# A change to a kernel

A Trainium2 kernel in Tile. Each change is traced through the code before it is run; then its result is given, and at the end why.

## The inputs

From the reference program:

~~~python
kernel_name = 'mk_macaron_d4_jaxref_r8_d9d932'
~~~

The reference program's inputs, by name, type and shape:

~~~text
L0_attn_x: float32 [4, 512, 128]
L0_attn_qkv_w: float32 [384, 128]
L0_attn_qkv_b: float32 [384]
L0_attn_proj_w: float32 [128, 128]
L0_attn_proj_b: float32 [128]
L0_attn_rel_pos_emb: float32 [255, 128]
L0_ffn_gate_w: float32 [8, 128]
L0_ffn_w1: float32 [8, 128, 512]
L0_ffn_b1: float32 [8, 512]
L0_ffn_w2: float32 [8, 512, 128]
L0_ffn_b2: float32 [8, 128]
L1_attn_Wq1: float32 [64, 128]
L1_attn_Wk1: float32 [64, 128]
L1_attn_Wq2: float32 [128, 128]
L1_attn_Wk2: float32 [128, 128]
L1_attn_Wv: float32 [128, 128]
L1_attn_Wo: float32 [128, 128]
L1_attn_bo: float32 [128]
L1_ffn_gate_weight: float32 [8, 128]
L1_ffn_w_gate: float32 [8, 64, 128]
L1_ffn_w_up: float32 [8, 64, 128]
L1_ffn_w_down: float32 [8, 128, 64]
L1_ffn_ws_gate: float32 [128, 128]
L1_ffn_ws_up: float32 [128, 128]
L1_ffn_ws_down: float32 [128, 128]
L2_attn_W_in: float32 [128, 256]
L2_attn_b_in: float32 [256]
L2_attn_W_out: float32 [128, 128]
L2_attn_b_out: float32 [128]
L2_ffn_w_gate: float32 [8, 128]
L2_ffn_w_in: float32 [8, 512, 128]
L2_ffn_w_out: float32 [8, 128, 512]
L3_attn_ln_gamma: float32 [128]
L3_attn_ln_beta: float32 [128]
L3_attn_W_qkv: float32 [384, 128]
L3_attn_b_qkv: float32 [384]
L3_attn_W_out: float32 [128, 128]
L3_attn_b_out: float32 [128]
L3_ffn_wg: float32 [128, 8]
L3_ffn_w1: float32 [8, 128, 512]
L3_ffn_b1: float32 [8, 512]
L3_ffn_w2: float32 [8, 512, 128]
L3_ffn_b2: float32 [8, 128]
~~~

## The kernel

This version passes the check below. Parts that the changes do not touch are left out, as marked.

~~~python
from contextlib import ExitStack
import concourse.bass as bass
import concourse.tile as tile
from concourse import mybir
from concourse.ap import dram_disjoint_views
from concourse.masks import make_identity
from concourse._compat import with_exitstack
FP = mybir.dt.float32
I32 = mybir.dt.int32
AF = mybir.ActivationFunctionType
ALU = mybir.AluOpType
AX = mybir.AxisListType
PSUM = bass.MemoryType.PSUM
DRAM = bass.MemoryType.DRAM
P = 128
D = 128
NB, S = 4, 512
T = NB * S
NT = S // P
TILES = NB * NT
E = 8
NH = 16
HD = 8
NG = 4
# ... lines 25 to 30 stand in the diff
R1, R2 = 4, 8
NEG = -1.0e30
HUGE = 3.0e38
EPS = 1e-5
@with_exitstack
def kernel_body(ctx: ExitStack, tc: tile.TileContext, a: dict, out: bass.AP):
    nc = tc.nc
    cpool = ctx.enter_context(tc.tile_pool(name="const", bufs=1))
    wpool = ctx.enter_context(tc.tile_pool(name="weights", bufs=1))
    work = ctx.enter_context(tc.tile_pool(name="work", bufs=2))
    small = ctx.enter_context(tc.tile_pool(name="small", bufs=4))
    stage = ctx.enter_context(tc.tile_pool(name="stage", bufs=5))
    dram = ctx.enter_context(tc.tile_pool(name="dram", bufs=1, space=DRAM))
    psum = ctx.enter_context(tc.tile_pool(name="psum", bufs=8, space=PSUM))
    def const(shape, name, dtype=FP):
        return cpool.tile(shape, dtype, name=name, tag=name)
    def bank(name):
        return psum.tile([P, 512], FP, name=name, tag="bank", bufs=8)
    def pair(name):
        return [bank(f"{name}_{u}") for u in range(2)]
    x_view = a["L0_attn_x"].rearrange("b (t p) d -> b p t d", p=P)
    out_view = out.rearrange("b (t p) d -> b p t d", p=P)
    xs = [const([P, NT, D], f"x{b}") for b in range(NB)]
    for b in range(NB):
        nc.sync.dma_start(xs[b], x_view[b])
    ident = const([P, P], "ident")
    make_identity(nc, ident)
    zeros = const([P, P], "zeros")
    nc.gpsimd.memset(zeros, 0.0)
    ones = const([P, P], "ones")
    nc.gpsimd.memset(ones, 1.0)
    flip = const([P, P], "flip")
    nc.gpsimd.affine_select(
        out=flip, in_=ones, pattern=[[1, P]], compare_op=ALU.is_equal, fill=0.0, base=-(P - 1), channel_multiplier=1
    )
    before = const([P, P], "before")
# ... lines 67 to 81 left out
    e_id = const([P, E], "e_id")
    nc.vector.tensor_copy(e_id, e_int)
    e_rank = const([P, E], "e_rank")
    nc.vector.tensor_scalar(e_rank, e_id, -1.0, float(E), ALU.mult, ALU.add)
    tok_int = const([P, 2 * TILES], "tok_int", I32)
# ... lines 87 to 100 stand in the diff
        nc.sync.dma_start(t, ap)
        return t
    def load_row(ap, name, tag=None):
# ... lines 104 to 107 left out
    def copy(dst, src):
        n_copies[0] += 1
        if n_copies[0] % 2:
            nc.vector.tensor_copy(dst, src)
        else:
            nc.scalar.copy(dst, src)
    def load_T(ap, rows, cols, name, tag=None):
        dst = pools["w"].tile([cols, rows], FP, name=name, tag=tag or name)
        m = min(rows, P)
        k = rows // m
        raw = stage.tile([m, k, cols], FP, name=f"raw_{name}", tag="raw")
        nc.sync.dma_start(raw, ap.rearrange("(k m) c -> m k c", m=m))
        ps = bank(f"ps_{name}")
        for i in range(k):
            nc.tensor.transpose(ps[:cols, i * m : (i + 1) * m], raw[:, i, :], ident[:m, :m])
        copy(dst, ps[:cols, :rows])
        return dst
    def norm(src, dst, tag):
        st = small.tile([P, NT, 6], FP, name=f"st_{tag}", tag="bn_st")
        mv = small.tile([P, NT, 2], FP, name=f"mv_{tag}", tag="bn_mv")
        rs = small.tile([P, NT], FP, name=f"rs_{tag}", tag="bn_rs")
        rstd = small.tile([P, NT], FP, name=f"rstd_{tag}", tag="bn_rstd")
        for t in range(NT):
            nc.vector.bn_stats(st[:, t, :], src[:, t, :])
            nc.vector.bn_aggr(mv[:, t, :], st[:, t, :])
        nc.vector.tensor_scalar(rs, mv[:, :, 1], EPS, None, ALU.add)
        nc.gpsimd.tensor_tensor(rstd, rs, mhalf, ALU.pow)
        for t in range(NT):
            nc.vector.tensor_scalar(
                dst[:, t, :], src[:, t, :], mv[:, t, 0:1], rstd[:, t : t + 1], ALU.subtract, ALU.mult
            )
    def transposed(src, tag):
        ps = bank(f"T_{tag}")
# ... lines 141 to 147 stand in the diff
        copy(nT, transposed(n, tag))
        return n, nT
    def bc(ap, shape):
        while len(ap.shape) < len(shape):
            ap = ap.unsqueeze(len(ap.shape))
        return ap.to_broadcast(shape)
    def bc_mid(ap, shape):
        return ap.unsqueeze(1).to_broadcast(shape)
    def route(pool, src, g, tag):
        mx = pool.tile([P, g], FP, name=f"mx_{tag}", tag=f"mx_{tag}")
        nc.vector.tensor_reduce(mx, src, AX.X, ALU.max)
        eq = pool.tile([P, g, E], FP, name=f"eq_{tag}", tag=f"eq_{tag}")
        nc.vector.tensor_tensor(eq, src, bc(mx, [P, g, E]), ALU.is_equal)
        nc.vector.tensor_tensor(eq, eq, bc_mid(e_rank, [P, g, E]), ALU.mult)
        first = pool.tile([P, g], FP, name=f"first_{tag}", tag=f"first_{tag}")
        nc.vector.tensor_reduce(first, eq, AX.X, ALU.max)
        mask = pool.tile([P, g, E], FP, name=f"mask_{tag}", tag=f"mask_{tag}")
        nc.vector.tensor_tensor(mask, eq, bc(first, [P, g, E]), ALU.is_equal)
        return mask, mx
    def without(pool, src, mask, g, low, tag):
        rest = pool.tile([P, g, E], FP, name=f"rest_{tag}", tag=f"rest_{tag}")
        nc.vector.scalar_tensor_tensor(rest, mask, low, src, ALU.mult, ALU.add)
        return rest
    def softmax(pool, lg, g, tag):
        mx = pool.tile([P, g], FP, name=f"smx_{tag}", tag=f"smx_{tag}")
        nc.vector.tensor_reduce(mx, lg, AX.X, ALU.max)
        pr = pool.tile([P, g, E], FP, name=f"pr_{tag}", tag=f"pr_{tag}")
        nc.vector.tensor_tensor(pr, lg, bc(mx, [P, g, E]), ALU.subtract)
        nc.scalar.activation(pr, pr, AF.Exp)
        sm = pool.tile([P, g], FP, name=f"sm_{tag}", tag=f"sm_{tag}")
        nc.vector.tensor_reduce(sm, pr, AX.X, ALU.add)
# ... lines 179 to 333 stand in the diff
        b1r = stage.tile([E * NC, P], FP, name=f"b1r_{tag}", tag="raw")
        nc.sync.dma_start(b1r, a[f"{pre}_b1"].rearrange("e (c f) -> (e c) f", f=P))
        b2 = wpool.tile([P, E, D], FP, name=f"b2_{tag}", tag="moe_b2")
        nc.sync.dma_start(b2, a[f"{pre}_b2"].partition_broadcast(P))
        for e in range(0, E, 2):
            nc.sync.dma_start(w1[:, e : e + 2, :], a[f"{pre}_w1"][e : e + 2].rearrange("e d f -> d e f"))
            nc.sync.dma_start(
                w2[:, e : e + 2], a[f"{pre}_w2"][e : e + 2].rearrange("e (c f) d -> f e c d", f=P)
            )
        b1T = wpool.tile([P, E * NC], FP, name=f"b1T_{tag}", tag="moe_b1T")
        ps = bank(f"b1_{tag}")
        nc.tensor.transpose(ps[:, : E * NC], b1r, ident[: E * NC, : E * NC])
        nc.vector.tensor_copy(b1T, ps[:, : E * NC])
        return w1, b1T, w2, b2
    vpads = []
    for i in range(2):
        v = const([P, NT, NH, SLOT], f"vpad{i}")
# ... lines 351 to 357 stand in the diff
            b, g = units[u]
            if g == 0:
                st["v", b] = begin(b)
                st["o", b] = pool.tile([P, NT, NG, NG * HD], FP, name=f"otok_{tag}{b}", tag="otok")
            st["qk", u] = project(b, g)
# ... lines 363 to 477 left out
        def normalized(u):
# ... lines 479 to 485 left out
            nc.vector.tensor_tensor(
# ... lines 487 to 489 left out
                ALU.mult,
            )
        def gathered(b):
# ... lines 493 to 503 stand in the diff
            for i in range(2):
                low = pool.tile([P, NT, P], FP, name=f"low{i}_{tag}", tag=f"low{i}", bufs=1)
                nc.gpsimd.memset(low, 0.0)
                lows.append(low)
        with tc.manual_schedule(engines={mybir.EngineType.PE}):
# ... lines 509 to 518 left out
            for u in range(n_units + 1):
                last = u - 1
                now, nxt = u < n_units, u + 1 < n_units
                for j in range(NT):
# ... lines 523 to 527 left out
                    else:
                        for x, y in (((0, 1), (2, 3)), ((2, 3), (0, 1))):
                            together(
                                largest(u + 1, j, x) if nxt else None,
                                by_key(u, j, y) if now else None,
                            )
                    taken = values_up_to if added else times_values
                    if j == 0 and last >= 0:
# ... lines 536 to 541 stand in the diff
                        normalized(last)
                    if j == 3 and last >= 0 and units[last][1] == NG - 1:
                        gathered(units[last][0])
                if last >= 0 and units[last][1] == NG - 1:
# ... lines 546 to 551 stand in the diff
        for t in range(NT):
            nc.tensor.matmul(ps[:, t * P : (t + 1) * P], nT[:, t * P : (t + 1) * P], wvT, start=True, stop=True)
        dst = v[:, :, :, :HD].rearrange("p t h d -> p (t h) d")
        src = ps.rearrange("p (t h d) -> p t h d", h=NH, d=HD)
        if bias is None:
# ... lines 557 to 562 left out
    def head_weights(w_ap, b_ap, tag):
        wT = load_T(w_ap, 3 * D, D, f"wqkvT_{tag}", "wqkvT")
        spread, biases = [], []
        for s in range(2):
# ... lines 567 to 582 left out
            nc.vector.tensor_scalar(bT, ps[:, :NG], 1.0 if s else float(HD) ** -0.5, None, ALU.mult)
            spread.append(w.rearrange("p g h s -> p g (h s)"))
            biases.append(bT)
        bv = load_row(b_ap[2 * D : 3 * D], f"bv_{tag}", "bv")
        return spread, biases, wT[:, 2 * D : 3 * D], bv
# ... lines 588 to 594 stand in the diff
                if scalar:
                    nc.scalar.activation(
                        t, ps, AF.Identity, bias=biases[0][:, g : g + 1], scale=float(HD) ** -0.5
                    )
                else:
                    nc.vector.tensor_scalar(t, ps, float(HD) ** -0.5, biases[0][:, g : g + 1], ALU.mult, ALU.add)
            else:
                nc.scalar.activation(t, ps, AF.Identity, bias=biases[1][:, g : g + 1])
# ... lines 603 to 614 stand in the diff
        rel = stage.tile([P, D], FP, name="rel", tag="raw")
        nc.sync.dma_start(rel, a["L0_attn_rel_pos_emb"][P - 1 : 2 * P - 1, :])
        tab = stage.tile([P, NH], FP, name="tab", tag="tab", bufs=1)
        nc.vector.tensor_reduce(tab, rel.rearrange("p (h d) -> p h d", d=HD), AX.X, ALU.add)
        ps = bank("tabT")
        nc.tensor.matmul(ps[:NH, :P], tab, flip, start=True, stop=True)
        last = stage.tile([NH, 1], FP, name="tab_last", tag="tab_last", bufs=1)
        nc.vector.tensor_copy(last, ps[:NH, 0:1])
        row = stage.tile([NH, 3 * P], FP, name="tab_row", tag="tab_row", bufs=1)
        nc.gpsimd.memset(row[:, :P], 0.0)
        nc.vector.tensor_scalar(row[:, P : 2 * P], ps[:NH, :P], last, None, ALU.subtract)
# ... lines 626 to 660 stand in the diff
                v = values(b, nTs[b], wvT, bv, f"a0_{b}")
                add_row(b, ob)
                return v
            def residual(b, po):
# ... lines 665 to 671 stand in the diff
        l1["gate"] = load_T(a["L1_ffn_gate_weight"], E, D, "gate1T")
        l1["wg"] = load_T(a["L1_ffn_w_gate"].rearrange("e i h -> (e i) h"), E * I1, D, "wg1T")
        l1["wu"] = load_T(a["L1_ffn_w_up"].rearrange("e i h -> (e i) h"), E * I1, D, "wu1T")
        l1["sg"] = load_T(a["L1_ffn_ws_gate"], D, D, "sg1T")
        l1["su"] = load_T(a["L1_ffn_ws_up"], D, D, "su1T")
        sd = load_T(a["L1_ffn_ws_down"], D, D, "sd1T")
        raw = stage.tile([P, E, I1], FP, name="raw_wd1", tag="raw")
        nc.sync.dma_start(raw, a["L1_ffn_w_down"].rearrange("e h i -> h e i"))
        ps = bank("wd1")
# ... lines 681 to 687 left out
        for s in ("q", "k"):
            n1 = load_T(a[f"L1_attn_W{s}1"], NH * R1, D, f"w{s}1T")
            n2 = load_T(a[f"L1_attn_W{s}2"], NH * R2, D, f"w{s}2T")
            w1 = pools["w"].tile([P, NH, R1, R2], FP, name=f"w{s}1e", tag=f"w{s}1e")
# ... lines 692 to 694 left out
            w2 = pools["w"].tile([P, NH, R1, R2], FP, name=f"w{s}2e", tag=f"w{s}2e")
# ... lines 696 to 702 left out
    def l1_ffn(i):
        def stage_fn():
            tag = f"f1{i}"
            with tc.tile_pool(name=tag, bufs=2) as pool:
                plg = bank(f"lg_{tag}")
                nTs = []
                for b in range(NB):
                    _, nT = normed(b, f"{tag}_{b}")
# ... lines 711 to 719 left out
                rest = without(pool, sc, m1, TILES, -4.0, tag)
                m2, s2 = route(pool, rest, TILES, f"{tag}_1")
                total = pool.tile([P, TILES], FP, name=f"total_{tag}", tag="total", bufs=1)
# ... lines 723 to 730 left out
                for b in range(NB):
                    nT = nTs[b]
# ... lines 733 to 750 left out
                    po = bank(f"o_{tag}_{b}").rearrange("p (t d) -> p t d", d=D)
                    for t in range(NT):
                        for c in range(NC + 1):
                            nc.tensor.matmul(
                                po[:, t, :],
                                h[:, c, t * P : (t + 1) * P],
                                l1["down"][c],
                                start=(c == 0),
# ... lines 759 to 766 stand in the diff
            nTs = {}
            future = pool.tile([P, S], FP, name="future", tag="future", bufs=1)
            nc.gpsimd.memset(future, 0.0)
            nc.gpsimd.affine_select(
                out=future, in_=future, pattern=[[-1, S]], compare_op=ALU.is_ge, fill=NEG, base=S - P,
                channel_multiplier=1,
            )
            def begin(b):
                _, nTs[b] = normed(b, f"a1_{b}")
                v = values(b, nTs[b], l1["wv"], None, f"a1_{b}")
                add_row(b, l1["bo"])
                return v
            def project(b, g):
# ... lines 780 to 786 stand in the diff
                    one = pool.tile([P, S], FP, name=f"{s}one{g}_a1_{b}", tag="one")
                    nc.scalar.activation(one, ps[0], AF.Copy, scale=float(R1 * R2) ** -0.5 if s == "q" else 1.0)
                    nc.vector.tensor_tensor(t, one, ps[1], ALU.mult)
                    qk.append(t)
                return qk
            def residual(b, po):
# ... lines 793 to 795 left out
    def prep_l2():
# ... lines 797 to 799 left out
            wi = stage.tile([P, NC, D], FP, name=f"wi2_{e}", tag="raw")
            nc.sync.dma_start(wi, a["L2_ffn_w_in"][e].rearrange("(c f) d -> f c d", f=P))
            wo = stage.tile([P, FF], FP, name=f"wo2_{e}", tag="raw")
# ... lines 803 to 806 left out
            woT = stage.tile([P, FF], FP, name=f"wo2T_{e}", tag="raw")
# ... lines 808 to 819 left out
    def l2_ffn(i):
        def stage_fn():
            tag = f"f2{i}"
            m = l2["m"].rearrange("p e d -> p (e d)")
            with tc.tile_pool(name=tag, bufs=2) as pool:
# ... lines 825 to 844 left out
                    gates = pool.tile([P, NT, E], FP, name=f"gates_{bt}", tag="gates")
# ... lines 846 to 866 left out
    def l2_attn():
        with tc.tile_pool(name="attn2", bufs=2) as pool:
# ... lines 869 to 871 left out
            for b in range(NB):
                tag = f"a2_{b}"
                _, nT = normed(b, tag)
# ... lines 875 to 877 left out
                gate = pool.tile([P, S], FP, name=f"gate_{tag}", tag="gate")
# ... lines 879 to 883 left out
                hs = pool.tile([P, S], FP, name=f"hs_{tag}", tag="hs")
                nc.vector.tensor_tensor_scan(hs, decay, gate, 0.0, ALU.mult, ALU.add)
                add_row(b, l2["b_out"])
                po = bank(f"o_{tag}").rearrange("p (t d) -> p t d", d=D)
                for t in range(NT):
# ... lines 889 to 898 stand in the diff
        ob = load_row(a["L3_attn_b_out"], "ob3", "ob")
        gr = stage.tile([2, D], FP, name="gb_rows", tag="gb_rows", bufs=1)
        nc.sync.dma_start(gr[0:1, :], a["L3_attn_ln_gamma"].unsqueeze(0))
        nc.sync.dma_start(gr[1:2, :], a["L3_attn_ln_beta"].unsqueeze(0))
        ps = bank("gb")
        nc.tensor.transpose(ps[:, :2], gr, ident[:2, :2])
# ... lines 905 to 923 stand in the diff
                nTs[b] = nT
                v = values(b, nT, wvT, bv, tag)
                nc.gpsimd.tensor_tensor(xs[b], xs[b], n, ALU.add)
                add_row(b, ob)
                return v
            def residual(b, po):
# ... lines 930 to 952 stand in the diff
    "L0_ffn_gate_w", "L0_ffn_w1", "L0_ffn_b1", "L0_ffn_w2", "L0_ffn_b2",
    "L1_attn_Wq1", "L1_attn_Wk1", "L1_attn_Wq2", "L1_attn_Wk2", "L1_attn_Wv", "L1_attn_Wo", "L1_attn_bo",
    "L1_ffn_gate_weight", "L1_ffn_w_gate", "L1_ffn_w_up", "L1_ffn_w_down",
# ... lines 956 to 980 left out
~~~

## The check

Each version is built for the chip and then run in the instruction-level simulator with its race detector on. The run must end, and the outputs must be finite and agree with the reference within bounds. A version can fail by a data race, a semaphore race, a deadlock, NaN or inf, wrong values, a read of memory that it has not written, or a refusal by the build. The simulator fills memory that was never written with NaN and refuses most reads of bytes that still belong to an earlier tile. Tile gives a tile its slot at its first write; tiles of one tag take their slots in the order in which the code first writes them, while other ready work may be reordered; a deadlock over slots is found when the kernel is built.

## Change 1, to the kernel above

~~~diff
--- before.py
+++ after.py
@@ -25,6 +25,7 @@
 SLOT = 32
 FF = 512
 NC = FF // P
+W = D + 2
 CAP0 = 320
 CAP3 = 512
 I1 = 64
@@ -87,14 +88,13 @@
     nc.gpsimd.iota(tok_int, pattern=[[P, 2 * TILES]], base=0, channel_multiplier=1)
     tok_id = const([P, 2 * TILES], "tok_id")
     nc.vector.tensor_copy(tok_id, tok_int)
-    def moe_scratch(i, cap, k):
-        n = E * cap
-        disp = dram.tile([n + k * T, D], FP, name=f"disp{i}", tag=f"disp{i}")
-        done = dram.tile([n, D], FP, name=f"done{i}", tag=f"done{i}")
-        nc.scalar.dma_start(
-            disp[0:n, :].rearrange("(s p) d -> p s d", p=P), zeros.unsqueeze(1).to_broadcast([P, n // P, D])
-        )
-        return disp, done
+    first_row = {}
+    for per in (-(-CAP0 // P), -(-CAP3 // P)):
+        first_row[per] = const([P, E], f"first_row{per}")
+        nc.vector.tensor_scalar(first_row[per], e_id, float(per * P), None, ALU.mult)
+    astray = const([P, W], "astray")
+    nc.gpsimd.memset(astray, 0.0)
+    nc.vector.tensor_scalar(astray[:, D : D + 1], tok_id[:, 0:1], float(2 * T), None, ALU.add)
     pools = {"w": wpool}
     def load(ap, shape, name):
         t = pools["w"].tile(shape, FP, name=name, tag=name)
@@ -141,7 +141,7 @@
         for t in range(NT):
             nc.tensor.transpose(ps[:, t * P : (t + 1) * P], src[:, t, :], ident)
         return ps
-    def normed(b, tag, bufs=4):
+    def normed(b, tag, bufs=3):
         n = work.tile([P, NT, D], FP, name=f"n_{tag}", tag="n", bufs=bufs)
         norm(xs[b], n, tag)
         nT = work.tile([P, S], FP, name=f"nT_{tag}", tag="nT", bufs=4)
@@ -179,155 +179,182 @@
         nc.vector.reciprocal(sm, sm)
         nc.vector.tensor_tensor(pr, pr, bc(sm, [P, g, E]), ALU.mult)
         return pr
-    def places(pool, masks, cap, tag):
-        k = len(masks)
-        g = k * TILES
-        m = masks[0]
-        if k > 1:
-            m = pool.tile([P, g, E], FP, name=f"m_{tag}", tag="pl_m")
-            for i in range(k):
-                nc.gpsimd.tensor_copy(m[:, i * TILES : (i + 1) * TILES, :], masks[i])
-        cur = m
-        step, i = 1, 0
-        while step < g:
-            nxt = pool.tile([P, g, E], FP, name=f"sum{i}_{tag}", tag=f"pl_sum{i % 2}")
-            nc.vector.tensor_copy(nxt[:, :step, :], cur[:, :step, :])
-            nc.vector.tensor_tensor(nxt[:, step:, :], cur[:, step:, :], cur[:, : g - step, :], ALU.add)
-            cur, step, i = nxt, 2 * step, i + 1
-        pre = pool.tile([P, g, E], FP, name=f"pre_{tag}", tag="pl_pre")
-        nc.vector.tensor_tensor(pre, cur, m, ALU.subtract)
-        ps = bank(f"rank_{tag}")
-        n = g * E
-        nc.tensor.matmul(ps[:, :n], before, m.rearrange("p g e -> p (g e)"), start=True, stop=False)
-        nc.tensor.matmul(ps[:, :n], ones, pre.rearrange("p g e -> p (g e)"), start=False, stop=True)
-        picked = pool.tile([P, g, E], FP, name=f"picked_{tag}", tag="pl_picked")
-        nc.vector.tensor_tensor(picked, m, ps[:, :n].rearrange("p (g e) -> p g e", e=E), ALU.mult)
-        rank = pool.tile([P, g], FP, name=f"rank_{tag}_sb", tag="pl_rank")
-        nc.vector.tensor_reduce(rank, picked, AX.X, ALU.add)
-        at = pool.tile([P, g, E], FP, name=f"at_{tag}", tag="pl_picked2")
-        nc.vector.tensor_tensor(at, m, bc_mid(e_id, [P, g, E]), ALU.mult)
-        expert = pool.tile([P, g], FP, name=f"expert_{tag}", tag="pl_expert")
-        nc.vector.tensor_reduce(expert, at, AX.X, ALU.add)
-        keep = pool.tile([P, g], FP, name=f"keep_{tag}", tag="pl_keep")
-        nc.vector.tensor_scalar(keep, rank, float(cap), None, ALU.is_lt)
-        nc.vector.tensor_scalar(rank, rank, float(cap - 1), None, ALU.min)
-        slot = pool.tile([P, g], FP, name=f"slot_{tag}", tag="pl_slot")
-        nc.vector.scalar_tensor_tensor(slot, expert, float(cap), rank, ALU.mult, ALU.add)
-        spare = pool.tile([P, g], FP, name=f"spare_{tag}", tag="pl_spare")
-        nc.vector.tensor_scalar(spare, tok_id[:, :g], float(E * cap), None, ALU.add)
-        to = pool.tile([P, g], FP, name=f"to_{tag}", tag="pl_to")
-        nc.vector.tensor_tensor(to, slot, spare, ALU.subtract)
-        nc.vector.tensor_tensor(to, to, keep, ALU.mult)
-        nc.vector.tensor_tensor(to, to, spare, ALU.add)
-        to_i = pool.tile([P, g], I32, name=f"to_i_{tag}", tag="pl_to_i")
-        nc.vector.tensor_copy(to_i, to)
-        slot_i = pool.tile([P, g], I32, name=f"slot_i_{tag}", tag="pl_slot_i")
-        nc.vector.tensor_copy(slot_i, slot)
-        return to_i, slot_i, keep
-    def experts(pool, disp, done, cap, w1, b1T, w2, b2, tag):
-        n = E * cap
-        dT = pool.tile([P, n], FP, name=f"dT_{tag}", tag="dT", bufs=1)
-        for s in range(0, n // P, NT):
-            d = pool.tile([P, NT, D], FP, name=f"d{s}_{tag}", tag="d", bufs=3)
-            nc.sync.dma_start(d, disp[s * P : (s + NT) * P, :].rearrange("(s p) d -> p s d", p=P))
-            copy(dT[:, s * P : (s + NT) * P], transposed(d, f"d{s}_{tag}"))
-        for e in range(E):
-            h = pool.tile([P, NC, cap], FP, name=f"h{e}_{tag}", tag="h", bufs=2)
-            for c in range(0, NC, 2):
-                ps = pair(f"h{e}_{c}_{tag}")
-                for u in range(2):
-                    nc.tensor.matmul(
-                        ps[u][:, :cap],
-                        w1[:, e, (c + u) * P : (c + u + 1) * P],
-                        dT[:, e * cap : (e + 1) * cap],
-                        start=True,
-                        stop=True,
-                    )
-                j = e * NC + c
-                nc.scalar.activation(h[:, c, :], ps[0][:, :cap], AF.Relu, bias=b1T[:, j : j + 1])
-                nc.vector.tensor_scalar(
-                    h[:, c + 1, :], ps[1][:, :cap], b1T[:, j + 1 : j + 2], 0.0, ALU.add, ALU.max
+    routing = ctx.enter_context(tc.tile_pool(name="routing", bufs=2))
+    class Mixture:
+        def __init__(self, tag, cap, k):
+            self.tag, self.cap, self.k = tag, cap, k
+            self.per = -(-cap // P)
+            self.rows = E * self.per * P
+            self.disp = dram.tile([self.rows + k * T, W], FP, name=f"disp_{tag}", tag=f"disp_{tag}")
+            self.res = dram.tile([2 * T + P, D], FP, name=f"res_{tag}", tag=f"res_{tag}")
+            self.to = dram_disjoint_views(self.disp, k * TILES)
+            self.back = dram_disjoint_views(self.res, E * self.per)
+            nc.scalar.dma_start(
+                self.disp[0 : self.rows, :].rearrange("(s p) d -> p s d", p=P),
+                astray.unsqueeze(1).to_broadcast([P, self.rows // P, W]),
+            )
+            self.ns, self.cum = {}, None
+            if k == 2:
+                self.m2 = routing.tile([P, TILES, E], FP, name=f"m2_{tag}", tag="m2", bufs=1)
+                self.pre2 = routing.tile([P, TILES + 1, E], FP, name=f"pre2_{tag}", tag="pre2", bufs=1)
+                nc.gpsimd.memset(self.pre2[:, 0, :], 0.0)
+                self.more2 = routing.tile([P, TILES, 2], FP, name=f"more2_{tag}", tag="more2", bufs=1)
+                nc.vector.tensor_copy(self.more2[:, :, 0], tok_id[:, TILES:])
+        def clear(self):
+            nc.scalar.dma_start(
+                self.res[0 : self.k * T, :].rearrange("(s p) d -> p s d", p=P),
+                zeros.unsqueeze(1).to_broadcast([P, self.k * TILES, D]),
+            )
+        def tokens(self, b, wT):
+            tag = f"{self.tag}_{b}"
+            n = work.tile([P, NT, W], FP, name=f"n_{tag}", tag="nm", bufs=4)
+            self.ns[b] = n
+            norm(xs[b], n[:, :, :D], tag)
+            yield
+            nT = work.tile([P, S], FP, name=f"nT_{tag}", tag="nT", bufs=4)
+            copy(nT, transposed(n[:, :, :D], tag))
+            yield
+            plg = bank(f"lg_{tag}")
+            for t in range(NT):
+                nc.tensor.matmul(
+                    plg[:, t * E : (t + 1) * E], nT[:, t * P : (t + 1) * P], wT, start=True, stop=True
                 )
-            po = bank(f"o{e}_{tag}").rearrange("p (s d) -> p s d", d=D)
-            o = pool.tile([P, NT, D], FP, name=f"o{e}_{tag}", tag="o", bufs=3)
-            whole, left = cap // P, cap % P
-            for s in range(whole + (left > 0)):
-                m = min(P, cap - s * P)
-                for c in range(NC):
-                    nc.tensor.matmul(
-                        po[:m, s, :], h[:, c, s * P : s * P + m], w2[:, e, c, :], start=(c == 0), stop=(c == NC - 1)
-                    )
-            row = e * cap
-            nc.vector.tensor_tensor(o[:, :whole, :], po[:, :whole, :], bc_mid(b2[:, e, :], [P, whole, D]), ALU.add)
-            nc.sync.dma_start(
-                done[row : row + whole * P, :].rearrange("(s p) d -> p s d", p=P), o[:, :whole, :]
-            )
-            if left:
-                nc.vector.tensor_tensor(o[:left, whole, :], po[:left, whole, :], b2[:left, e, :], ALU.add)
-                nc.sync.dma_start(done[row + whole * P : row + cap, :], o[:left, whole, :])
-    def moe(get_wT, w, cap, k, scratch, tag, between=None):
-        disp, done = scratch
-        views = dram_disjoint_views(disp, k * TILES)
-        w1, b1T, w2, b2 = w
-        with ExitStack() as es:
-            pool = es.enter_context(tc.tile_pool(name=f"moe_{tag}", bufs=1))
-            plg = bank(f"lg_{tag}")
-            wT = get_wT()
-            ns = []
-            for b in range(NB):
-                n, nT = normed(b, f"{tag}_{b}")
-                ns.append(n)
-                for t in range(NT):
-                    i = b * NT + t
-                    nc.tensor.matmul(
-                        plg[:, i * E : (i + 1) * E], nT[:, t * P : (t + 1) * P], wT, start=True, stop=True
-                    )
-            lg = plg[:, : TILES * E].rearrange("p (g e) -> p g e", e=E)
-            pr = softmax(pool, lg, TILES, tag)
-            mask, best = route(pool, pr, TILES, f"{tag}_0")
-            masks, gates = [mask], [best]
-            if k == 2:
-                rest = without(pool, pr, mask, TILES, -4.0, tag)
-                mask2, second = route(pool, rest, TILES, f"{tag}_1")
-                masks.append(mask2)
-                total = pool.tile([P, TILES], FP, name=f"total_{tag}", tag="total")
+            pr = softmax(routing, plg[:, : NT * E].rearrange("p (g e) -> p g e", e=E), NT, "r")
+            mask, best = route(routing, pr, NT, "r0")
+            gate = n[:, :, D + 1]
+            if self.k == 1:
+                nc.vector.tensor_scalar(gate, best, 0.5, None, ALU.mult)
+            else:
+                rest = without(routing, pr, mask, NT, -4.0, "r")
+                mask2, second = route(routing, rest, NT, "r1")
+                total = routing.tile([P, NT], FP, name=f"total_{tag}", tag="total")
                 nc.vector.tensor_tensor(total, best, second, ALU.add)
                 nc.vector.reciprocal(total, total)
-                gates = []
-                for j, s in enumerate((best, second)):
-                    gt = pool.tile([P, TILES], FP, name=f"gate{j}_{tag}", tag=f"gate{j}")
-                    nc.vector.tensor_tensor(gt, s, total, ALU.mult)
-                    gates.append(gt)
-            to_i, slot_i, keep = places(pool, masks, cap, tag)
-            for i in range(k * TILES):
-                b, t = divmod(i % TILES, NT)
+                nc.vector.scalar_tensor_tensor(gate, best, 0.5, total, ALU.mult, ALU.mult)
+                part = slice(b * NT, (b + 1) * NT)
+                nc.vector.scalar_tensor_tensor(
+                    self.more2[:, part, 1], second, 0.5, total, ALU.mult, ALU.mult
+                )
+                nc.gpsimd.tensor_copy(self.m2[:, part, :], mask2)
+                for i in range(b * NT, (b + 1) * NT):
+                    nc.gpsimd.tensor_tensor(
+                        self.pre2[:, i + 1, :], self.pre2[:, i, :], mask2[:, i - b * NT, :], ALU.add
+                    )
+            nc.vector.tensor_copy(n[:, :, D], tok_id[:, b * NT : (b + 1) * NT])
+            pre = routing.tile([P, NT + 1, E], FP, name=f"pre_{tag}", tag="pre")
+            if self.cum is None:
+                nc.vector.memset(pre[:, 0, :], 0.0)
+            else:
+                nc.vector.tensor_copy(pre[:, 0, :], self.cum)
+            for t in range(NT):
+                nc.vector.tensor_tensor(pre[:, t + 1, :], pre[:, t, :], mask[:, t, :], ALU.add)
+            self.cum = pre[:, NT, :]
+            yield
+            to = self.places(mask, pre[:, :NT, :], NT, b * NT, tag)
+            self.send(b, to, 0, b * NT)
+        def places(self, mask, pre, g, i0, tag):
+            n = g * E
+            ps = bank(f"rank_{tag}")
+            nc.tensor.matmul(ps[:, :n], before, mask.rearrange("p g e -> p (g e)"), start=True, stop=False)
+            nc.tensor.matmul(ps[:, :n], ones, pre.rearrange("p g e -> p (g e)"), start=False, stop=True)
+            rank = ps[:, :n].rearrange("p (g e) -> p g e", e=E)
+            def tile(name, shape, dtype=FP):
+                return routing.tile(shape, dtype, name=f"{name}_{tag}", tag=f"{name}{g}")
+            kept = tile("kept", [P, g, E])
+            nc.vector.scalar_tensor_tensor(kept, rank, float(self.cap), mask, ALU.is_lt, ALU.mult)
+            at = tile("at", [P, g, E])
+            nc.vector.tensor_tensor(at, rank, bc_mid(first_row[self.per], [P, g, E]), ALU.add)
+            nc.vector.tensor_tensor(at, at, kept, ALU.mult)
+            slot = tile("slot", [P, g])
+            nc.vector.tensor_reduce(slot, at, AX.X, ALU.add)
+            keep = tile("keep", [P, g])
+            nc.vector.tensor_reduce(keep, kept, AX.X, ALU.add)
+            spare = tile("spare", [P, g])
+            nc.vector.tensor_scalar(spare, tok_id[:, i0 : i0 + g], float(self.rows), None, ALU.add)
+            nc.vector.tensor_tensor(slot, slot, spare, ALU.add)
+            nc.vector.tensor_tensor(keep, keep, spare, ALU.mult)
+            to = tile("to", [P, g], I32)
+            nc.vector.tensor_tensor(to, slot, keep, ALU.subtract)
+            return to
+        def send(self, b, to, c0, i0):
+            for t in range(NT):
                 nc.gpsimd.indirect_dma_start(
-                    out=views[i][:, :],
-                    out_offset=bass.IndirectOffsetOnAxis(ap=to_i[:, i : i + 1], axis=0),
-                    in_=ns[b][:, t, :],
+                    out=self.to[i0 + t][:, :],
+                    out_offset=bass.IndirectOffsetOnAxis(ap=to[:, c0 + t : c0 + t + 1], axis=0),
+                    in_=self.ns[b][:, t, :],
                     in_offset=None,
                 )
-            scale = pool.tile([P, k * TILES], FP, name=f"scale_{tag}", tag="scale")
-            for j in range(k):
-                part = slice(j * TILES, (j + 1) * TILES)
-                nc.vector.scalar_tensor_tensor(scale[:, part], gates[j], 0.5, keep[:, part], ALU.mult, ALU.mult)
-            if between is not None:
-                between()
-            experts(pool, disp, done, cap, w1, b1T, w2, b2, tag)
-            for i in range(TILES):
-                b, t = divmod(i, NT)
-                for j in range(k):
-                    q = j * TILES + i
-                    got = pool.tile([P, D], FP, name=f"got{q}_{tag}", tag="got", bufs=6)
-                    nc.gpsimd.indirect_dma_start(
-                        out=got,
-                        out_offset=None,
-                        in_=done[:, :],
-                        in_offset=bass.IndirectOffsetOnAxis(ap=slot_i[:, q : q + 1], axis=0),
+        def second_choices(self):
+            if self.k == 1:
+                return
+            tag = f"2{self.tag}"
+            pre = routing.tile([P, TILES, E], FP, name=f"pre_{tag}", tag="pre2all", bufs=1)
+            nc.vector.tensor_tensor(
+                pre, self.pre2[:, :TILES, :], bc_mid(self.cum, [P, TILES, E]), ALU.add
+            )
+            to = self.places(self.m2, pre, TILES, TILES, tag)
+            for b in range(NB):
+                nc.vector.tensor_copy(self.ns[b][:, :, D:], self.more2[:, b * NT : (b + 1) * NT, :])
+                self.send(b, to, b * NT, TILES + b * NT)
+        def experts(self, w):
+            w1, b1T, w2, b2 = w
+            cap, per, whole, left = self.cap, self.per, self.cap // P, self.cap % P
+            with tc.tile_pool(name=f"moe_{self.tag}", bufs=2) as pool:
+                for e in range(E):
+                    tag = f"{e}_{self.tag}"
+                    d = pool.tile([P, per, W], FP, name=f"d{tag}", tag="d", bufs=3)
+                    row = e * per * P
+                    nc.sync.dma_start(d, self.disp[row : row + per * P, :].rearrange("(s p) d -> p s d", p=P))
+                    back = pool.tile([P, per], I32, name=f"back{tag}", tag="back", bufs=3)
+                    nc.vector.tensor_copy(back, d[:, :, D])
+                    ps = bank(f"dT{tag}")
+                    for s in range(per):
+                        m = min(P, cap - s * P)
+                        nc.tensor.transpose(ps[:, s * P : s * P + m], d[:m, s, :D], ident[:m, :m])
+                    dT = pool.tile([P, cap], FP, name=f"dT{tag}", tag="dT")
+                    copy(dT, ps[:, :cap])
+                    h = pool.tile([P, NC, cap], FP, name=f"h{tag}", tag="h")
+                    for c in range(0, NC, 2):
+                        ps = pair(f"h{c}_{tag}")
+                        for u in range(2):
+                            nc.tensor.matmul(
+                                ps[u][:, :cap], w1[:, e, (c + u) * P : (c + u + 1) * P], dT, start=True, stop=True
+                            )
+                        j = e * NC + c
+                        nc.scalar.activation(h[:, c, :], ps[0][:, :cap], AF.Relu, bias=b1T[:, j : j + 1])
+                        nc.vector.tensor_scalar(
+                            h[:, c + 1, :], ps[1][:, :cap], b1T[:, j + 1 : j + 2], 0.0, ALU.add, ALU.max
+                        )
+                    po = bank(f"o{tag}").rearrange("p (s d) -> p s d", d=D)
+                    o = pool.tile([P, per, D], FP, name=f"o{tag}", tag="o")
+                    y = pool.tile([P, per, D], FP, name=f"y{tag}", tag="y", bufs=3)
+                    for s in range(per):
+                        m = min(P, cap - s * P)
+                        for c in range(NC):
+                            nc.tensor.matmul(
+                                po[:m, s, :], h[:, c, s * P : s * P + m], w2[:, e, c, :],
+                                start=(c == 0), stop=(c == NC - 1),
+                            )
+                    nc.vector.tensor_tensor(
+                        o[:, :whole, :], po[:, :whole, :], bc_mid(b2[:, e, :], [P, whole, D]), ALU.add
                     )
-                    nc.vector.scalar_tensor_tensor(
-                        xs[b][:, t, :], got, scale[:, q : q + 1], xs[b][:, t, :], ALU.mult, ALU.add
-                    )
+                    if left:
+                        nc.vector.tensor_tensor(o[:left, whole, :], po[:left, whole, :], b2[:left, e, :], ALU.add)
+                    for s in range(per):
+                        m = min(P, cap - s * P)
+                        nc.scalar.activation(y[:m, s, :], o[:m, s, :], AF.Copy, scale=d[:m, s, D + 1 : D + 2])
+                        nc.gpsimd.indirect_dma_start(
+                            out=self.back[e * per + s][:, :],
+                            out_offset=bass.IndirectOffsetOnAxis(ap=back[:m, s : s + 1], axis=0),
+                            in_=y[:m, s, :],
+                            in_offset=None,
+                        )
+        def combine(self, b):
+            for j in range(self.k):
+                row = j * T + b * S
+                r = work.tile([P, NT, D], FP, name=f"r{j}{b}_{self.tag}", tag="n", bufs=3)
+                nc.sync.dma_start(r, self.res[row : row + S, :].rearrange("(t p) d -> p t d", p=P))
+                nc.vector.tensor_tensor(xs[b], xs[b], r, ALU.add)
     def moe_weights(pre, tag):
         w1 = wpool.tile([P, E, FF], FP, name=f"w1_{tag}", tag="moe_w1")
         w2 = wpool.tile([P, E, NC, D], FP, name=f"w2_{tag}", tag="moe_w2")
@@ -351,7 +378,7 @@
         nc.gpsimd.memset(v, 0.0)
         nc.gpsimd.memset(v[:, :, :, HD : HD + 1].rearrange("p t h o -> p (t h o)"), 1.0)
         vpads.append(v)
-    def attention(pool, tag, begin, project, residual, owT, added):
+    def attention(pool, tag, begin, project, residual, owT, added, after=None):
         units = [(b, g) for b in range(NB) for g in range(NG)]
         st = {}
         def start(u):
@@ -493,11 +520,17 @@
             oT = pool.tile([P, S], FP, name=f"oT_{tag}{b}", tag="ou", bufs=3)
             copy(oT, transposed(st["o", b].rearrange("p t g c -> p t (g c)"), f"oT_{tag}{b}"))
             st["oT", b] = oT
+        rest = []
         def ended(b):
             po = bank(f"proj_{tag}{b}").rearrange("p (t d) -> p t d", d=D)
             for t in range(NT):
                 nc.tensor.matmul(po[:, t, :], st["oT", b][:, t * P : (t + 1) * P], owT, start=True, stop=True)
             residual(b, po)
+            if after is not None:
+                rest.append(after(b))
+        def go_on():
+            if rest and next(rest[0], "end") == "end":
+                rest.pop(0)
         n_units = len(units)
         if not added:
             lows = []
@@ -536,6 +569,8 @@
                         taken(last, NT - 1)
                     if j > 0 and now:
                         taken(u, j - 1)
+                    if j % 2 == 0:
+                        go_on()
                     if j == 1 and u + 2 < n_units:
                         start(u + 2)
                     if j == 2 and last >= 0:
@@ -546,6 +581,8 @@
                     ended(units[last][0])
                 if nxt and not added:
                     lowered(u + 1)
+            while rest:
+                go_on()
     def values(b, nT, wvT, bias, tag):
         v = vpads[b % 2]
         ps = bank(f"v_{tag}")
@@ -588,7 +625,7 @@
     def heads(pool, nT, spread, biases, g, tag, scalar=False):
         qk = []
         for s in range(2):
-            t = pool.tile([P, S], FP, name=f"qk{s}{g}_{tag}", tag=f"qk{s}", bufs=4)
+            t = pool.tile([P, S], FP, name=f"qk{s}{g}_{tag}", tag=f"qk{s}", bufs=3)
             ps = bank(f"ps_qk{s}{g}_{tag}")
             nc.tensor.matmul(ps, spread[s][:, g, :], nT, start=True, stop=True)
             if s == 0:
@@ -603,12 +640,7 @@
             qk.append(t)
         return qk
     l0 = {}
-    scratch0 = [moe_scratch(f"0{i}", CAP0, 1) for i in range(2)]
-    def l0_gate():
-        if "gate" not in l0:
-            l0["gate"] = load_T(a["L0_ffn_gate_w"], E, D, "gate0T")
-        return l0["gate"]
-    def prep_l0_attn():
+    def prep_l0_attn(pool):
         qkv = head_weights(a["L0_attn_qkv_w"], a["L0_attn_qkv_b"], "l0")
         owT = load_T(a["L0_attn_proj_w"], D, D, "ow0T", "owT")
         ob = load_row(a["L0_attn_proj_b"], "ob0", "ob")
@@ -626,35 +658,23 @@
         nc.gpsimd.memset(row[:, 2 * P :], NEG)
         rows = dram.tile([NH, 3 * P], FP, name="tab_rows", tag="tab_rows")
         nc.sync.dma_start(rows, row)
-        l0["attn"] = qkv, owT, ob, rows
-    def l0_ffn(i):
-        def stage_fn():
-            if i == 0:
-                l0["w"] = moe_weights("L0_ffn", "l0")
-            moe(l0_gate, l0["w"], CAP0, 1, scratch0[i], f"f0{i}", prep_l0_attn if i == 0 else prep_l1)
-        return stage_fn
+        table = pool.tile([P, NH, S], FP, name="table", tag="table", bufs=1)
+        nc.gpsimd.memset(table[:, :, : S - 2 * P], 0.0)
+        for h in range(0, NH, 2):
+            rev = stage.tile([P, 2, 2 * P], FP, name=f"rev{h}", tag="raw")
+            nc.sync.dma_start(
+                rev,
+                bass.AP(tensor=rows.tensor, offset=rows.offset + h * 3 * P, ap=[[1, P], [3 * P, 2], [1, 2 * P]]),
+            )
+            ps = bank(f"turned{h}")
+            nc.tensor.matmul(ps, flip, rev.rearrange("p h s -> p (h s)"), start=True, stop=True)
+            copy(table[:, h : h + 2, S - 2 * P :], ps.rearrange("p (h s) -> p h s", h=2))
+        l0["attn"] = qkv, owT, ob, table
     def add_row(b, row):
         nc.gpsimd.tensor_tensor(xs[b], xs[b], bc_mid(row, [P, NT, D]), ALU.add)
-    def l0_attn():
-        (spread, biases, wvT, bv), owT, ob, rows = l0["attn"]
+    def l0_attn(after):
+        (spread, biases, wvT, bv), owT, ob, table = l0["attn"]
         with tc.tile_pool(name="attn0", bufs=2) as pool:
-            table = pool.tile([P, NH, S], FP, name="table", tag="table", bufs=1)
-            nc.gpsimd.memset(table[:, :, : S - 2 * P], 0.0)
-            for g in range(NG):
-                rev = pool.tile([P, 4, 2 * P], FP, name=f"rev{g}", tag="rev")
-                nc.sync.dma_start(
-                    rev,
-                    bass.AP(
-                        tensor=rows.tensor, offset=rows.offset + g * 4 * 3 * P, ap=[[1, P], [3 * P, 4], [1, 2 * P]]
-                    ),
-                )
-                for u in range(2):
-                    ps = bank(f"turned{g}{u}")
-                    nc.tensor.matmul(
-                        ps, flip, rev[:, 2 * u : 2 * u + 2, :].rearrange("p h s -> p (h s)"), start=True, stop=True
-                    )
-                    h = 4 * g + 2 * u
-                    copy(table[:, h : h + 2, S - 2 * P :], ps.rearrange("p (h s) -> p h s", h=2))
             nTs = {}
             def begin(b):
                 _, nTs[b] = normed(b, f"a0_{b}")
@@ -665,7 +685,7 @@
                 nc.vector.tensor_tensor(xs[b], po, xs[b], ALU.add)
             attention(
                 pool, "a0_", begin, lambda b, g: heads(pool, nTs[b], spread, biases, g, f"a0_{b}"), residual,
-                owT, lambda h: table[:, h, :],
+                owT, lambda h: table[:, h, :], after,
             )
     l1 = {}
     def prep_l1():
@@ -759,8 +779,6 @@
                                 stop=(c == NC),
                             )
                     nc.vector.scalar_tensor_tensor(xs[b], po, 0.5, xs[b], ALU.mult, ALU.add)
-                if i == 0:
-                    prep_l2()
         return stage_fn
     def l1_attn():
         with tc.tile_pool(name="attn1", bufs=2) as pool:
@@ -780,7 +798,7 @@
                 qk = []
                 for s in ("q", "k"):
                     w1, w2 = l1[s]
-                    t = pool.tile([P, S], FP, name=f"{s}{g}_a1_{b}_sb", tag=f"qk_{s}", bufs=4)
+                    t = pool.tile([P, S], FP, name=f"{s}{g}_a1_{b}_sb", tag=f"qk_{s}", bufs=3)
                     ps = pair(f"{s}{g}_a1_{b}")
                     for u, w in enumerate((w1, w2)):
                         nc.tensor.matmul(ps[u], w[:, g * P : (g + 1) * P], nTs[b], start=True, stop=True)
@@ -889,10 +907,10 @@
                     nc.tensor.matmul(po[:, t, :], hs[:, t * P : (t + 1) * P], l2["w_out"], start=True, stop=True)
                 nc.vector.tensor_tensor(xs[b], po, xs[b], ALU.add)
     l3 = {}
-    scratch3 = [moe_scratch(f"3{i}", CAP3, 2) for i in range(2)]
     def prep_l3_ffn():
         l3["w"] = moe_weights("L3_ffn", "l3")
-        l3["gate"] = load(a["L3_ffn_wg"], [P, E], "gate3")
+        l3["gate"] = wpool.tile([P, E], FP, name="gate3", tag="gate3")
+        nc.sync.dma_start(l3["gate"], a["L3_ffn_wg"])
     def prep_l3_attn():
         qkv = head_weights(a["L3_attn_W_qkv"], a["L3_attn_b_qkv"], "l3")
         owT = load_T(a["L3_attn_W_out"], D, D, "ow3T", "owT")
@@ -905,19 +923,15 @@
         gb = wpool.tile([P, 2], FP, name="gb", tag="gb")
         nc.vector.tensor_copy(gb, ps[:, :2])
         l3["attn"] = qkv, owT, ob, gb
-    def l3_ffn(i):
-        def stage_fn():
-            moe(lambda: l3["gate"], l3["w"], CAP3, 2, scratch3[i], f"f3{i}", prep_l3_attn if i == 0 else None)
-        return stage_fn
-    def l3_attn():
+    def l3_attn(after):
         (spread, biases, wvT, bv), owT, ob, gb = l3["attn"]
         with tc.tile_pool(name="attn3", bufs=2) as pool:
             nTs = {}
             def begin(b):
                 tag = f"a3_{b}"
-                n = work.tile([P, NT, D], FP, name=f"n_{tag}", tag="n", bufs=4)
+                n = work.tile([P, NT, D], FP, name=f"n_{tag}", tag="n", bufs=3)
                 norm(xs[b], n, tag)
-                n2 = work.tile([P, NT, D], FP, name=f"n2_{tag}", tag="n", bufs=4)
+                n2 = work.tile([P, NT, D], FP, name=f"n2_{tag}", tag="n", bufs=3)
                 norm(n, n2, f"2{tag}")
                 nT = work.tile([P, S], FP, name=f"nT_{tag}", tag="nT", bufs=4)
                 nc.vector.tensor_scalar(nT, transposed(n2, tag), gb[:, 0:1], gb[:, 1:2], ALU.mult, ALU.add)
@@ -930,23 +944,53 @@
                 nc.vector.tensor_tensor(xs[b], po, xs[b], ALU.add)
             attention(
                 pool, "a3_", begin, lambda b, g: heads(pool, nTs[b], spread, biases, g, f"a3_{b}", True), residual,
-                owT, None,
-            )
-    l0_ffn(0)()
-    l0_attn()
+                owT, None, after,
+            )
+    def whole(parts):
+        for _ in parts:
+            pass
+    l0["gate"] = load_T(a["L0_ffn_gate_w"], E, D, "gate0T")
+    with tc.tile_pool(name="tables", bufs=1) as tables:
+        f00 = Mixture("f00", CAP0, 1)
+        l0["w"] = moe_weights("L0_ffn", "l0")
+        f00.clear()
+        for b in range(NB):
+            whole(f00.tokens(b, l0["gate"]))
+        prep_l0_attn(tables)
+        f00.experts(l0["w"])
+        f01 = Mixture("f01", CAP0, 1)
+        f01.clear()
+        for b in range(NB):
+            f00.combine(b)
+        l0_attn(lambda b: f01.tokens(b, l0["gate"]))
     with tc.tile_pool(name="weights12", bufs=1) as mid:
         pools["w"] = mid
-        for run in (
-            l0_ffn(1),
-            l1_ffn(0), l1_attn, l1_ffn(1),
-            l2_ffn(0), l2_attn, l2_ffn(1),
-        ):
+        prep_l1()
+        f01.experts(l0["w"])
+        prep_l2()
+        for b in range(NB):
+            f01.combine(b)
+        f30 = Mixture("f30", CAP3, 2)
+        f30.clear()
+        l1_ffn(0)()
+        prep_l3_ffn()
+        for run in (l1_attn, l1_ffn(1), l2_ffn(0), l2_attn, l2_ffn(1)):
             run()
         pools["w"] = wpool
-    prep_l3_ffn()
-    for run in (l3_ffn(0), l3_attn, l3_ffn(1)):
-        run()
     for b in range(NB):
+        whole(f30.tokens(b, l3["gate"]))
+    f30.second_choices()
+    prep_l3_attn()
+    f30.experts(l3["w"])
+    f31 = Mixture("f31", CAP3, 2)
+    f31.clear()
+    for b in range(NB):
+        f30.combine(b)
+    l3_attn(lambda b: f31.tokens(b, l3["gate"]))
+    f31.second_choices()
+    f31.experts(l3["w"])
+    for b in range(NB):
+        f31.combine(b)
         nc.sync.dma_start(out_view[b], xs[b])
 _INS = [
     "L0_attn_x", "L0_attn_qkv_w", "L0_attn_qkv_b", "L0_attn_proj_w", "L0_attn_proj_b", "L0_attn_rel_pos_emb",
~~~

### Trace

1. Hunks in order.
- `W = D + 2` = 130: a token row gains an id column (128) and a gate column (129).
- `moe_scratch` goes; constants `first_row[3]`, `first_row[4]` and `astray` [128,130] come.
- `normed`: tag "n" drops from 4 to 3 slots.
- `places`/`experts`/`moe` become `Mixture`: pool "routing" (bufs 2), tag "nm" (4 slots), DRAM `disp` and `res`, scatters out and back.
- `attention` gains `after`, `rest`, `go_on`, inside `manual_schedule` for PE.
- `heads` and layer 1 `project`: qk tags drop from 4 to 3 slots.
- `table` is built in `prep_l0_attn`, pool "tables"; `rev` moves to tag "raw".
- `prep_l2` and `prep_l3_ffn` move earlier; `gate3` goes to `wpool`.
- `l3_attn`: "n" with 3 slots.
- The driver is rewritten; the output DMA follows `f31.combine(b)`.

2. Indices. CAP0 320: per 3, rows 8·3·128 = 3072, `disp` 5120 rows. `to = slot + spare - keep·spare`: a kept token goes to e·384 + rank, a dropped one to 3072 + id, at most 5119. CAP3 512: per 4, rows 4096, `disp` 8192; second choices use `tok_id[:, 16:32]` = 2048..4095, so at most 8191. Indices within one DMA are unique. `pre` carries `self.cum` across batches, and `second_choices` adds the final `cum`, the same order as the old prefix sum over 32 columns. "pre" has 2 slots: `pre` of b reads `cum` from b-1's slot and writes the other.

3. Are unwritten bytes read? `n` columns 0..127 come from `norm`, 128 from `tok_id`, 129 from `gate`, all before `send`. `disp[0:rows]` is filled from `astray`: id 4096 + p, gate 0, so empty slots return to `res` rows 4096..4223, inside 2T + P = 4224 rows and never read. `clear` zeroes rows 0..kT, exactly what `combine` reads. For cap 320, s = 2 has m = 64, and `po`, `o`, `y` are written and read as `[:64]`. `more2[:, :, D:]` shapes match [128,4,2]. Nothing unwritten turns up.

4. Slot counts. "n": `combine` takes r, adds, releases; `l3_attn.begin` holds n and n2, two of 3. Layer 1 keeps `nTs` under "nT", still 4. In attention, "nT" order is a0, a1, (start(u+2) at u = 2), a2 at u = 6, f0 after `ended(0)` at u = 4, second `go_on` at u = 5 j = 2: order a0, a1, f0, a2, then f1 needs a0's slot, last read at project(0,3), long done. "nm": f00 tiles are released after their sends; f30's after `second_choices`, before f31's first write. No cycle here.

5. qk with 3 slots: `start(u + 2)` at j == 1 of unit u writes unit u+2's tile into the slot of unit u-1. Its values step `taken(last, NT - 1)` comes at j == 0, before it, and units u and u+1 hold the other two slots. Three live tiles fit three slots provided unit u-1's score matmuls precede j == 1; lines 523 to 527 are left out.

6. Do the moved weight loads deadlock? `moe_w1` has 1 slot. `prep_l3_ffn` now follows `l1_ffn(0)`, after `f01.experts(l0["w"])`, the last reader of the layer 0 copy. `prep_l1` precedes `f01.experts` but writes into `mid`. `prep_l3_attn` reuses "wqkvT", "owT", "ob" after `l0_attn`. Each wait points backwards in program order.

7. `go_on` under the PE manual order. `tokens(0)` yields three times: u = 5 j = 0 norm, j = 2 transposes, u = 6 j = 0 logits, j = 2 `places` and `send`. The fourth `next` finishes the body and returns "end". `tokens(3)` drains in `while rest`. Every PE instruction added depends only on earlier-written work. `plg` is read by `softmax` and freed at once; `rank` likewise. Each takes one of 8 banks briefly. How many banks attention holds at those points is in lines left out.

8. PSUM rules. The `rank` bank: `start=True` then `start=False` over the same n = 32 or 128 columns, one group. `kept` and `at` each take one PSUM tensor input, the limit that the Trainium skill, PSUM — Partial Sum Buffer, gives for VectorE. `po[:m, s]` groups run one after another; a later start clears bits only, of finished groups. `turned{h}`: 512 columns, one bank. GpSimd touches only `mask2`, `pre2`, `m2`, all SBUF.

9. The `rev` AP: offset h·384, steps [1,128], [384,2], [1,256]; for h = 14 the last element is 5376 + 127 + 384 + 255 = 6142 < 6144. Same data as the earlier four-head form.

10. Do the return scatters collide? `self.back = dram_disjoint_views(self.res, E * self.per)` declares the 24 or 32 scatters disjoint, so no order is drawn between them. Real tokens land on distinct rows. Empty slots do not: `astray[:, D]` is 4096 + p for every block s of every expert. With k = 1, 2048 tokens spread over 8·320 = 2560 slots that are scattered, so at least 512 slots are empty. They target only 128 rows, so by counting, different DMAs write the same `res` row 4096 + p. Concretely, an expert with about 256 tokens leaves block s = 2, partitions 0..63, largely empty, and every such expert writes rows 4096..4159.

11. Does anything else order those DMAs? `y` has 3 slots: the write of y for expert e+3 waits for expert e's scatters to finish reading it. Experts e and e+1 use different slots of `y` and `back`, so their scatters have no wait between them. The shared GpSimd queue gives none: the Trainium skill, DMA: Bandwidth & Descriptors, states that two DMAs on one engine and queue are not ordered and only the completion semaphore orders them. The old code kept spare rows unique per token (`E * cap + tok_id`) under its disjoint views, and `self.to` still does; `self.back` breaks that promise. Bias-driven output times gate 0 gives zeros, and the bytes are never read, so outputs are unaffected; the overlap is a write against a write that nothing orders.

12. Space. "n" and qk shrink; "nm" adds 4·2080 bytes, "routing" a few KiB, and `table` (32 KiB) now lives beside `moe_f00`, whose `dT` fell from 10 KiB to 2.5 KiB. `mid` with layer 2 weights now sits beside `moe_f01`. The total cannot be formed, since the weight tiles are in omitted lines.

13. Weighing. Indices, slots, PSUM flags and first writes close. A build refusal for space or a slot cycle would come first but has no printed support. The overlap of steps 10 and 11 is certain for any routing, met in `f00.experts`, rows 4096 onward of `res_f00`. It goes unreported only if indirect writes through these views are not compared row by row; the Trainium skill does not say. The forecast is a data race in DRAM, with a pass as the next most likely result.

Verdict before the run: it fails with a data race (chance of passing: 42 in 100).

### Result

The version failed with a data race.

~~~text
RaceCondition: Single-core race (core 0)
WRITE(res_f00_138) without proper synchronization with prior op WRITE(res_f00_138) that updates DMASW0_49 to 80, but this WRITE only waited on DMASW0_49 >= 64. Both are SDMA packets (numbered per (queue, engine) ring, over the whole run, in the order their producers registered them): prior is packet #32 on SWDGE queue 0 (qPoolDynamic) engine 8; current is packet #38 on SWDGE queue 0 (qPoolDynamic) engine 8: same ring (engine 8), but no packet from #32 up to (not including) #38 carries DMB or WB, and a bit on the later packet itself orders nothing before it. Remedy: DMB or WB on the earlier pac [cut]
Prior Instruction I-912 :  PL DMACopy wait:S[Activation_49]>=44 out=[dt.float32@res_f00_138_set:[[128, 4224], [1, 128]]] in=[dt.float32@y5_f00_890_set+128:[[384, 128], [1, 128]], dt.int32@back5_f00_867_set+1:[[3, 128], [1, 1]], R[Pool_last_index_910]] queue=qPoolDynamic mode=Copy oob_is_err=True cce_op=AluOpType.bypass single_packet=False ant_dge_precooked=False  update:S[DMASW0_49]+=16
Current Instruction I-1016 :  PL DMACopy wait:S[Activation_49]>=54 out=[dt.float32@res_f00_138_set:[[128, 4224], [1, 128]]] in=[dt.float32@y7_f00_994_set+128:[[384, 128], [1, 128]], dt.int32@back7_f00_971_set+1:[[3, 128], [1, 1]], R[Pool_last_index_1014]] queue=qPoolDynamic mode=Copy oob_is_err=True cce_op=AluOpType.bypass single_packet=False ant_dge_precooked=False  update:S[DMASW6_49]+=16
~~~

## Trying a fix

Steps 10 and 11 found this: I-912 scatters y5 block 1 and I-1016 y7 block 1 into res_f00_138 at shared rows 4096 + p; packets #32 and #38 on engine 8 are unordered. Every empty slot needs its own row, in all four mixtures.

~~~diff
--- before.py
+++ after.py
@@ -95,5 +95,5 @@
     astray = const([P, W], "astray")
     nc.gpsimd.memset(astray, 0.0)
-    nc.vector.tensor_scalar(astray[:, D : D + 1], tok_id[:, 0:1], float(2 * T), None, ALU.add)
+    nc.vector.memset(astray[:, D : D + 1], float(2 * T))
     pools = {"w": wpool}
     def load(ap, shape, name):
@@ -187,5 +187,5 @@
             self.rows = E * self.per * P
             self.disp = dram.tile([self.rows + k * T, W], FP, name=f"disp_{tag}", tag=f"disp_{tag}")
-            self.res = dram.tile([2 * T + P, D], FP, name=f"res_{tag}", tag=f"res_{tag}")
+            self.res = dram.tile([2 * T + self.rows, D], FP, name=f"res_{tag}", tag=f"res_{tag}")
             self.to = dram_disjoint_views(self.disp, k * TILES)
             self.back = dram_disjoint_views(self.res, E * self.per)
@@ -307,5 +307,9 @@
                     nc.sync.dma_start(d, self.disp[row : row + per * P, :].rearrange("(s p) d -> p s d", p=P))
                     back = pool.tile([P, per], I32, name=f"back{tag}", tag="back", bufs=3)
-                    nc.vector.tensor_copy(back, d[:, :, D])
+                    away = pool.tile([P, per], FP, name=f"away{tag}", tag="away")
+                    nc.vector.scalar_tensor_tensor(
+                        away, d[:, :, D], float(2 * T), tok_id[:, e * per : (e + 1) * per], ALU.is_ge, ALU.mult
+                    )
+                    nc.vector.tensor_tensor(back, d[:, :, D], away, ALU.add)
                     ps = bank(f"dT{tag}")
                     for s in range(per):
~~~

An empty slot in block g = e·per + s goes to row 4096 + 128g + p, at most 7167 or 8191, inside the enlarged res. Ids below 4096 stay unchanged, so the disjoint views hold. The tok_id table has 32 columns, enough for 24 or 32 blocks. Risks are the space of one tiny tile, the larger DRAM tiles, and a slot or race fault elsewhere that the first report hid; these lower the odds moderately. Chance of passing: 77 in 100.

The patched version passed the check.

The run confirms that distinct filler rows end the reported race and that no further fault hid behind it; it was not run on a chip. The patch cures the fault: no wait is added, and the views and scatters stay. It gives up DRAM for a larger `res`, one small tile `away` and one more VectorE instruction per expert. The class serves all four mixtures, so no other place needs mending.

## Why change 1 failed

The rule that decides is the promise of `dram_disjoint_views`: scatters get no order from one another for writing through different such views, so their rows must differ wherever no other wait orders the DMAs. Before the change `slot_i` was only read through, and `done` was written by direct DMAs to separate ranges. By the code only the checker objects: `combine` reads rows below k·T, never the spare ones (not run on a chip).

The trace in hindsight. Steps 10 and 11 decided it.

Step 8 is false in "GpSimd touches only `mask2`, `pre2`, `m2`": it also memsets `astray` and `table` and issues the scatters, none in PSUM. Step 3 misnames an operand: the code has no `more2[:, :, D:]`; the slice is `self.ns[b][:, :, D:]`, and its shape does match that of the `more2` part copied into it. Step 12 counts `mid` beside `moe_f01` as new, but the old driver also ran `l0_ffn(1)`, whose pool is `moe_f01`, inside `mid`.

Steps 5, 7 and 12 rested on left-out lines. The build succeeded, and the patched version passed, which settles their doubts about slots, banks and space. Step 13's doubt is settled too: the detector compares indirect writes made through these views.

To carry over. When indirect scatters go through `dram_disjoint_views`, check that every row written, filler and spare rows included, is unique across all the DMAs that no other wait orders, not only within one. Rows that are never read still count as unordered writes.
